# Reordering of the first batch's start-up work: unit order, padding of the stacked keys and queries, and LayerNorm statistics spread over the early units

A Trainium2 kernel in raw Bass, reviewed for correctness before it was run.

## The reference

~~~python
import numpy as np
import jax
import jax.numpy as jnp
def _softmax(x, axis=-1):
    return jax.nn.softmax(x, axis=axis)
def _gelu(x):
    return jax.nn.gelu(x, approximate=True)
def _silu(x):
    return jax.nn.silu(x)
def _sigmoid(x):
    return jax.nn.sigmoid(x)
def _layernorm(x, axis=-1, eps=1e-05):
    m = jnp.mean(x, axis=axis, keepdims=True)
    v = jnp.var(x, axis=axis, keepdims=True)
    return (x - m) / jnp.sqrt(v + eps)
def _scatter_add(tgt, idx, src, axis=0):
    return tgt.at[idx].add(src)
def _segment_sum(src, seg, n):
    return jax.ops.segment_sum(src, seg, n)
kernel_name = 'mk_flamingo_gated_d1_seqx_r4_ea3924'
def setup_inputs(seed: int=0):
    np.random.seed(seed)
    _w = jnp.asarray
    def _rec_inputs():
        import jax
        import jax.numpy as jnp
        _rk = jax.random.key(seed)
        x = -0.0002928 + 1 * jax.random.normal(jax.random.fold_in(_rk, 1), (4, 512, 256), jnp.float32)
        _lenS = 512 - jax.random.randint(jax.random.fold_in(_rk, 7), (4,), 0, max(1, 512 // 4) + 1, jnp.int32)
        _lenS2 = 512 - jax.random.randint(jax.random.fold_in(_rk, 8), (4,), 0, max(1, 512 // 4) + 1, jnp.int32)
        _ctx_1024P = jax.random.normal(jax.random.fold_in(_rk, 11), (4, 16, 256), jnp.float32)
        _ctx_1024c = jax.random.dirichlet(jax.random.fold_in(_rk, 511), 0.3 * jnp.ones((16,), jnp.float32), (4, 512))
        _ctx_1024t = jnp.einsum('bsk,bkd->bsd', _ctx_1024c, _ctx_1024P)
        _ctx_1024t = _ctx_1024t * jax.lax.rsqrt(jnp.mean(jnp.square(_ctx_1024t)) + 1e-12) * 0.953939
        ctx_1024 = -1.39393e-06 + 0.999914 * (_ctx_1024t + 0.3 * jax.random.normal(jax.random.fold_in(_rk, 611), (4, 512, 256), jnp.float32))
        _g = jax.random.normal(jax.random.fold_in(_rk, 9001), (2, 1), jnp.float32)
        _g = jnp.sign(_g) * jnp.maximum(jnp.abs(_g), 1.0) + (_g == 0) * 1.0
        g_xattn = _g[0]
        g_ffn = _g[1]
        return (x, ctx_1024, g_xattn, g_ffn)
    x, ctx_1024, g_xattn, g_ffn = _rec_inputs()
    def _L0_xattn_setup():
        import jax, jax.numpy as jnp
        import numpy as np
        B, TQ, TK = (2, 512, 512)
        X_TO_DIM = 256
        X_FROM_DIM = 256
        HIDDEN = 256
        H = 16
        DH = HIDDEN // H
        key = jax.random.key(seed)
        ks = jax.random.split(key, 10)
        s = 0.02
        return {'x_to': jax.random.normal(ks[0], (B, TQ, X_TO_DIM), dtype=jnp.float32), 'x_from': jax.random.normal(ks[1], (B, TK, X_FROM_DIM), dtype=jnp.float32), 'Wq': jax.random.normal(ks[2], (H, X_TO_DIM, DH), dtype=jnp.float32) * s, 'bq': jax.random.normal(ks[3], (H, DH), dtype=jnp.float32) * s, 'Wk': jax.random.normal(ks[4], (H, X_FROM_DIM, DH), dtype=jnp.float32) * s, 'bk': jax.random.normal(ks[5], (H, DH), dtype=jnp.float32) * s, 'Wv': jax.random.normal(ks[6], (H, X_FROM_DIM, DH), dtype=jnp.float32) * s, 'bv': jax.random.normal(ks[7], (H, DH), dtype=jnp.float32) * s, 'Wo': jax.random.normal(ks[8], (HIDDEN, HIDDEN), dtype=jnp.float32) * s, 'bo': jax.random.normal(ks[9], (HIDDEN,), dtype=jnp.float32) * s}
    _L0_xattn_all = _L0_xattn_setup()
    _L0_xattn_in = {k: v for k, v in _L0_xattn_all.items() if k in ('Wq', 'bq', 'Wk', 'bk', 'Wv', 'bv', 'Wo', 'bo')}
    del _L0_xattn_all
    def _L0_ffn_setup():
        import jax, jax.numpy as jnp
        import numpy as np
        NUM_EXPERTS = 8
        TOP_K = 2
        key = jax.random.key(seed)
        ks = jax.random.split(key, 5)
        B, L, E, H, N = (2, 512, 256, 512, NUM_EXPERTS)
        return {'x': jax.random.normal(ks[0], (B, L, E), dtype=jnp.float32), 'gate_kernel': jax.random.normal(ks[1], (E, N), dtype=jnp.float32) / np.sqrt(E), 'w0_kernel': jax.random.normal(ks[2], (N, E, H), dtype=jnp.float32) / np.sqrt(E), 'w1_kernel': jax.random.normal(ks[3], (N, E, H), dtype=jnp.float32) / np.sqrt(E), 'wo_kernel': jax.random.normal(ks[4], (N, H, E), dtype=jnp.float32) / np.sqrt(H)}
    _L0_ffn_all = _L0_ffn_setup()
    _L0_ffn_in = {k: v for k, v in _L0_ffn_all.items() if k in ('gate_kernel', 'w0_kernel', 'w1_kernel', 'wo_kernel')}
    del _L0_ffn_all
    return {'x': x, 'ctx_1024': ctx_1024, 'g_xattn': g_xattn, 'g_ffn': g_ffn, 'L0_xattn_Wq': _L0_xattn_in['Wq'], 'L0_xattn_bq': _L0_xattn_in['bq'], 'L0_xattn_Wk': _L0_xattn_in['Wk'], 'L0_xattn_bk': _L0_xattn_in['bk'], 'L0_xattn_Wv': _L0_xattn_in['Wv'], 'L0_xattn_bv': _L0_xattn_in['bv'], 'L0_xattn_Wo': _L0_xattn_in['Wo'], 'L0_xattn_bo': _L0_xattn_in['bo'], 'L0_ffn_gate_kernel': _L0_ffn_in['gate_kernel'], 'L0_ffn_w0_kernel': _L0_ffn_in['w0_kernel'], 'L0_ffn_w1_kernel': _L0_ffn_in['w1_kernel'], 'L0_ffn_wo_kernel': _L0_ffn_in['wo_kernel']}
def reference(x, ctx_1024, g_xattn, g_ffn, L0_xattn_Wq, L0_xattn_bq, L0_xattn_Wk, L0_xattn_bk, L0_xattn_Wv, L0_xattn_bv, L0_xattn_Wo, L0_xattn_bo, L0_ffn_gate_kernel, L0_ffn_w0_kernel, L0_ffn_w1_kernel, L0_ffn_wo_kernel):
    import jax
    import jax.numpy as jnp
    def _L0_xattn_ref(x_to, x_from, Wq, bq, Wk, bk, Wv, bv, Wo, bo):
        import jax, jax.numpy as jnp
        import numpy as np
        B, TQ, TK = (2, 512, 512)
        X_TO_DIM = 256
        X_FROM_DIM = 256
        HIDDEN = 256
        H = 16
        DH = HIDDEN // H
        q = jnp.einsum('btf,hfd->bhtd', x_to, Wq) + bq[None, :, None, :]
        k = jnp.einsum('bsf,hfd->bhsd', x_from, Wk) + bk[None, :, None, :]
        v = jnp.einsum('bsf,hfd->bhsd', x_from, Wv) + bv[None, :, None, :]
        scores = jnp.einsum('bhtd,bhsd->bhts', q, k) / jnp.sqrt(jnp.float32(DH))
        attn = jax.nn.softmax(scores, axis=-1)
        out = jnp.einsum('bhts,bhsd->bhtd', attn, v)
        concat = jnp.transpose(out, (0, 2, 1, 3)).reshape(out.shape[0], out.shape[2], H * DH)
        return concat @ Wo.T + bo
    def _L0_ffn_ref(x, gate_kernel, w0_kernel, w1_kernel, wo_kernel):
        import jax, jax.numpy as jnp
        import numpy as np
        NUM_EXPERTS = 8
        TOP_K = 2
        B, L, E = x.shape
        gate_logits = jnp.einsum('ble,en->bln', x, gate_kernel)
        top_k_weights, top_k_indices = jax.lax.top_k(gate_logits, TOP_K)
        softmax_probs = jax.nn.softmax(top_k_weights.astype(jnp.float32), axis=-1)
        weights = jnp.zeros_like(gate_logits)
        b_idx = jnp.arange(B)[:, None, None]
        l_idx = jnp.arange(L)[:, None]
        weights = weights.at[b_idx, l_idx, top_k_indices].set(softmax_probs)
        layer_w0 = jnp.einsum('ble,neh->blnh', x, w0_kernel)
        layer_w1 = jnp.einsum('ble,neh->blnh', x, w1_kernel)
        layer_mult = jax.nn.silu(layer_w0) * layer_w1
        intermediate = jnp.einsum('blnh,nhe->blne', layer_mult, wo_kernel)
        output = jnp.einsum('blne,bln->ble', intermediate, weights)
        return output
    x = x + jnp.tanh(g_xattn[0]) * _L0_xattn_ref(_layernorm(x, axis=-1), ctx_1024, L0_xattn_Wq, L0_xattn_bq, L0_xattn_Wk, L0_xattn_bk, L0_xattn_Wv, L0_xattn_bv, L0_xattn_Wo, L0_xattn_bo)
    x = x + jnp.tanh(g_ffn[0]) * _L0_ffn_ref(_layernorm(x, axis=-1), L0_ffn_gate_kernel, L0_ffn_w0_kernel, L0_ffn_w1_kernel, L0_ffn_wo_kernel)
    return x
_drawn_inputs = setup_inputs
def setup_inputs(seed=0):
    import zlib
    import numpy as np
    out = dict(_drawn_inputs(seed))
    spreads = {}
    factors = {'L0_xattn_Wq': 8.0,
     'L0_xattn_bq': 8.0,
     'L0_xattn_Wk': 4.507,
     'L0_xattn_bk': 8.0,
     'L0_xattn_bv': 2.699}
    for name, (base, spread) in spreads.items():
        noise = np.random.default_rng([zlib.crc32(name.encode()), seed]).standard_normal(out[name].shape)
        drawn = base * np.exp(spread * noise) if base else spread * noise
        out[name] = jnp.asarray(drawn.astype(out[name].dtype))
    for name, factor in factors.items():
        out[name] = (out[name] * factor).astype(out[name].dtype)
    return out
~~~

## The kernel before

This version passed the check below.

Parts that the change does not touch are left out, as marked.

~~~python
import concourse.bass as bass
from concourse import mybir
from contextlib import ExitStack
F32 = mybir.dt.float32
F16 = mybir.dt.float16
I32 = mybir.dt.int32
U32 = mybir.dt.uint32
ALU = mybir.AluOpType
ACT = mybir.ActivationFunctionType
AX_X = mybir.AxisListType.X
P = 128
EPS = 1e-5
WSCALE = 16.0
MSCALE = 256.0
def program(nc, x, ctxT, g_xattn, g_ffn, wq, bq, wk, bk, wv, bv, woT, bo, gate, w0, w1, wo, out):
    TOKENS, D = x.shape
    B, _, S = ctxT.shape
    KD = D // P
    TT = S // P
    TILES = TOKENS // P
    H = 16
    DH = D // H
    G = 4
    NG = H // G
    VW = DH + 1
    KS_ROWS = 3 * DH
    SLOTS = NG * TT
    _, NE = gate.shape
    HID = w0.shape[2]
    KH = HID // P
    REGION = TOKENS
    NT = (2 * TOKENS + NE * (P - 1)) // P
    SPARE = (NE - 1) * REGION + NT * P
    SCORE_SCALE = 1.0 / (float(DH) ** 0.5 * WSCALE * WSCALE)
    with ExitStack() as ctx:
        def sb(name, shape, dt):
            return ctx.enter_context(nc.sbuf_tensor(name, shape, dt))
        def psum(name, shape, dt=F32):
            return ctx.enter_context(nc.psum_tensor(name, shape, dt))
        def sem(name):
            return ctx.enter_context(nc.semaphore(name))
        ident = sb("ident", [P, P], F32)
        pad = sb("pad", [P, 1], F32)
        WE = sb("WE", [P, NE, 6, KD * HID], F16)
        last_expert = WE[:, NE - 1, :, :].rearrange("p a n -> p (a n)")
        X = sb("X", [P, TILES, D], F32)
# ... lines 47 to 67 left out
        QS = last_expert[:, 0:4096].rearrange("p (h s) -> p h s", h=H // 2)
        KS = sb("KS", [P, H // 2, 2, S], F16)
        V = sb("V", [P, 2, TT, H, VW], F32)
        mx = sb("mx", [P, 2, TT, G], F32)
        mrow = sb("mrow", [G, NG, S], F16)
        E = sb("E", [P, 4, 2, S], F32)
        OT = sb("OT", [P, 2, S], F32)
# ... lines 75 to 107 left out
        tile_s = sb("tile_s", [1, NT], I32)
        slots_f = sb("slots_f", [P, 2, TILES], F32)
        Ef = E[:, :, :, :].rearrange("p a b n -> p (a b n)")
        xg = Ef[:, 0:512].rearrange("p (b d) -> p b d", b=2)
# ... lines 112 to 121 left out
        rows_d = nc.dram_tensor("rows_by_token", (TOKENS + P, D), F32, kind="Internal").ap()
        slot_d = nc.dram_tensor("entry_by_slot", (SPARE, 2), I32, kind="Internal").ap()
        SC = psum("SC", [P, 2, 2, S])
        PV = psum("PV", [P, S])
        NB = 3
        WB = psum("WB", [P, NB, 512])
        HB = SC
        TX, TM, YB = WB[:, 0, :], WB[:, 1, :], (WB[:, 2, :], PV)
        s_x0 = sem("x_first_batch_loaded")
        s_x = sem("x_other_batches_loaded")
        s_wk = sem("key_weights_loaded")
        s_wq = sem("query_weights_loaded")
# ... lines 134 to 138 left out
        s_vone = sem("value_ones_set")
        s_qpad = sem("query_rows_padded")
        s_pad = sem("zero_made")
        s_kpad = sem("key_rows_padded")
        s_zpad = sem("other_heads_rows_cleared")
        s_wh = sem("weight_high_parts_made")
# ... lines 145 to 147 left out
        s_tanh = sem("gains_tanh_made")
        s_stats = sem("variances_ready")
        s_sqrt = sem("deviations_ready")
        s_xn = sem("rows_normalised")
        s_xbo = sem("output_bias_added")
        s_fill = sem("work_bank_filled")
# ... lines 154 to 188 left out
        NL = 4
        s_ids = [sem(f"tile_entries_loaded{i}") for i in range(NL)]
        s_xg = [sem(f"tile_rows_gathered{i}") for i in range(2)]
        s_tx = sem("tile_turned")
        s_xs = sem("tile_split")
        s_h = sem("hidden_sums_done")
        s_silu = sem("silu_done")
        s_mid = sem("middle_done")
        s_tm = sem("middle_turned")
        s_ms = sem("middle_split")
        s_y = sem("expert_output_done")
        s_ysb = sem("expert_output_copied")
        s_base = sem("attention_result_stored")
        s_add = sem("expert_output_added")
        slot_units = {s: [] for s in range(-1, B * SLOTS + 12)}
        def place(s, *unit):
            slot_units[s].append(unit)
        for b in range(B):
            base = SLOTS * (b - 1)
            at = (lambda o: -1) if b == 0 else (lambda o: base + o)
            if b == 0:
                for c in range(2):
                    place(-1, "k", b, c)
            for k in range(KD):
                place(at(0 + k), "xt", b, k)
            for c in range(2):
                if b:
                    place(at(2 + c), "k", b, c)
                place(at(2 + c), "q", b, c)
            for h in range(2):
                place(at(4 + h), "v", b, h)
        early = {(0, 0): (-1, -1), (0, 1): (0, 2), (0, 2): (2, 5), (0, 3): (5, 8)}
        for b in range(B):
            for g in range(NG):
                home = SLOTS * b + 4 * g
                first, last = early.get((b, g), (home - 10, home - 7))
                for n in range(TT * G):
                    place(first + (last - first + 1) * n // (TT * G), "max", b, g, n // G, n % G)
                place(last, "mt", b, g)
                place(home + 5, "ot", b, g)
        for b in range(B):
            end = SLOTS * (b + 1)
            for c in range(2):
                place(end + 4, "at", b, c)
            for h in range(2):
                place(end + 5, "wo", b, h)
            for k in range(KD):
                place(end + 7, "xt2", b, k)
            place(end + 8, "gate", b)
            place(end + 10, "rank", b)
        order = [u for s in sorted(slot_units) for u in slot_units[s]]
        number = {u: n for n, u in enumerate(order)}
        def emptied(eng, *unit):
            eng.wait_ge(s_free, number[unit] + 1)
# ... lines 243 to 252 left out
        def _(sp):
            xr = x.rearrange("(t p) d -> p t d", p=P)
            sp.dma_start(stage[:, 1, :, :], wk.rearrange("(k p) n -> p k n", p=P)).then_inc(s_wk, 16)
            sp.dma_start(X[:, 0:TT, :], xr[:, 0:TT, :]).then_inc(s_x0, 16)
            sp.dma_start(stage[:, 0, :, :], wq.rearrange("(k p) n -> p k n", p=P)).then_inc(s_wq, 16)
            for n, v in enumerate((bq, bk)):
                sp.dma_start(bq_s[:, n, :], v).then_inc(s_qkbias, 16)
            for n, w in ((2, wv), (3, woT)):
                sp.dma_start(stage[:, n, :, :], w.rearrange("(k p) n -> p k n", p=P)).then_inc(s_w2, 16)
            sp.dma_start(X[:, TT:TILES, :], xr[:, TT:TILES, :]).then_inc(s_x, 16)
            for t, v in ((bv_b, bv), (bo_b, bo)):
                sp.dma_start(t[:, :], v.rearrange("(a n) -> a n", a=1).broadcast_to([P, D])).then_inc(s_small, 16)
            sp.dma_start(g32[:, :, :], gate.rearrange("(k p) n -> p k n", p=P)).then_inc(s_gate, 16)
            for n, v in enumerate((g_xattn, g_ffn)):
                sp.dma_start(gains[:, n:n + 1], v.rearrange("(a n) -> a n", a=1).broadcast_to([P, 1])).then_inc(s_small, 16)
            def stack(t, b, g):
                if b:
                    sp.wait_ge(s_score, 2 * (SLOTS * (b - 1) + TT * (g + 1)))
                elif g == 0:
                    sp.wait_ge(*(s_qpad, 2) if t == 0 else (s_kpad, 1))
                    sp.wait_ge(s_zpad, 2)
                if g == 0:
                    emptied(sp, "qk"[t], b, 1)
                for r in range(2):
                    i = 2 * g + r
                    for o, part in enumerate(((0, 0, 1), (0, 1, 0))[t]):
                        rows = slice(64 * r + DH * o, 64 * r + DH * (o + 1))
                        to = QS[rows, 2 * g:2 * g + 2, :] if t == 0 else KS[rows, 2 * g:2 * g + 2, r, :]
                        sp.dma_start(to, nat[DH * i:DH * i + DH, t, part, :, :]).then_inc(s_stack[g], 16)
            def stack_keys(b, g):
                stack(1, b, g)
            def stack_queries(b, g):
                stack(0, b, g)
            def maxima(b, g):
                emptied(sp, "mt", b, g)
                for r in range(2):
                    row = 64 * r + KS_ROWS
                    sp.dma_start(QS[row:row + 1, 2 * g:2 * g + 2, :],
                                 mrow[2 * r:2 * r + 2, g, :]).then_inc(s_mrow[g], 16)
            def store_rows(b, g):
# ... lines 293 to 306 left out
            for b in range(B):
                jobs.append((SLOTS * (b + 1) + 7, 2, store_rows, b, 0))
                jobs.append((SLOTS * (b + 1) + 8, 3, store_base, b, 0))
                for g in range(NG):
                    home = SLOTS * b + 4 * g
                    jobs.append((home - 12 if b else -4 + 0.6 * g, 0, stack_keys, b, g))
                    jobs.append((home - 12 if b else -3 + 0.6 * g, 0.5, stack_queries, b, g))
                    jobs.append((early.get((b, g), (0, home - 7))[1], 1, maxima, b, g))
            for _, _, job, b, g in sorted(jobs, key=lambda j: (j[0], j[1], j[3], j[4])):
                job(b, g)
            def load_entries(i, lane):
                at = sp.value_load(tile_s[0:1, bass.ds(i, 1)], min_val=0, max_val=SPARE - P)
                if since(i, NL):
                    sp.wait_ge(s_ids[lane], (i - lane) * (16 // NL))
                sp.dma_start(filled[:, bass.ds(i, 1), :], slot_d[bass.ds(at, P), :].rearrange(
                    "p (a c) -> p a c", a=1)).then_inc(s_ids[lane], 16)
            sp.wait_ge(s_idput, 16 * 2 * TILES)
            sp.wait_ge(s_tiles, 1)
            for i in range(NL):
# ... lines 326 to 329 left out
                    load_entries(i + lane, lane)
            for i in range(whole, NT):
                load_entries(i, i % NL)
            sp.wait_ge(s_base, 16 * B)
            sp.wait_ge(s_add, 16 * NT)
        @block.gpsimd
        def _(pool):
            steps = [0]
            def step(ins):
                steps[0] += 1
                ins.then_inc(s_pool, 1)
                pool.wait_ge(s_pool, steps[0])
            pool.dma_start(c32[:, :, :], ctxT[0].rearrange("(k p) s -> p k s", p=P)).then_inc(s_ctx, 16)
            nc.gpsimd.memset(pad[:, :], 0.0).then_inc(s_pad, 1)
            step(nc.gpsimd.memset(ident[:, :], 0.0))
            nc.gpsimd.affine_select(out=ident[:, :], in_=ident[:, :], compare_op=ALU.not_equal, fill=1.0,
                                    base=0, pattern=[[-1, P]], channel_multiplier=1).then_inc(s_ident, 1)
            pool.wait_ge(s_ident, 1)
            def pad_keys():
                step(nc.gpsimd.memset(KS[32:64, :, 0, :], -MSCALE))
                nc.gpsimd.memset(KS[96:128, :, 1, :], -MSCALE).then_inc(s_kpad, 1)
                pool.wait_ge(s_kpad, 1)
            def constants():
                step(nc.gpsimd.memset(ones[:, :], 1.0))
                step(nc.gpsimd.memset(earlier[:, :], 1.0))
                step(nc.gpsimd.affine_select(out=earlier[:, :], in_=earlier[:, :], compare_op=ALU.is_gt, fill=0.0,
                                             base=0, pattern=[[1, P]], channel_multiplier=-1))
                step(nc.gpsimd.iota(iota_e[:, :], pattern=[[1, NE]], base=0, channel_multiplier=0,
                                    allow_small_or_imprecise_dtypes=True))
                step(nc.gpsimd.iota(iota_t[:, :], pattern=[[1, NT]], base=0, channel_multiplier=0,
                                    allow_small_or_imprecise_dtypes=True))
                step(nc.gpsimd.iota(next_slot[:, :], pattern=[[REGION, NE]], base=0, channel_multiplier=0,
                                    allow_small_or_imprecise_dtypes=True))
                nc.gpsimd.iota(entry[:, :, :, 0], pattern=[[P, TILES], [0, 2]], base=0,
                               channel_multiplier=1).then_inc(s_const, 1)
            def load_part(n):
                e, m = divmod(n, 3)
                src = (w0, w1, wo)[m][e]
                pool.dma_start(part_stage(n).rearrange("p (k n) -> p k n", n=src.shape[1]),
                               src.rearrange("(k p) n -> p k n", p=P)).then_inc(s_we[n % 2], 16)
            def low_part(n):
                e, m = divmod(n, 3)
                if n == 0:
                    pool.wait_ge(s_wl, 3)
                    load_part(0)
                    load_part(1)
                pool.wait_ge(s_w16, n + 1)
                nc.gpsimd.tensor_tensor(WE[:, e, 2 * m + 1, :], part_stage(n), WE[:, e, 2 * m, :],
                                        ALU.subtract).then_inc(s_wsplit, 1)
                pool.wait_ge(s_wsplit, n + 1)
                load_part(n + 2)
            def low_context(b):
                pool.wait_ge(s_cth, b + 1)
                nc.gpsimd.tensor_tensor(ctl[:, :, :], c32[:, :, :], cth[:, :, :], ALU.subtract).then_inc(s_ctsplit, 1)
                if b + 1 < B:
                    pool.wait_ge(s_ctsplit, b + 1)
                    pool.dma_start(c32[:, :, :], ctxT[b + 1].rearrange("(k p) s -> p k s", p=P)).then_inc(s_ctx, 16)
            def output_bias(b):
                pool.wait_ge(s_xn, b + 1)
                if b == 0:
                    pool.wait_ge(s_bias, 1)
                rows = X[:, TT * b:TT * (b + 1), :]
                nc.gpsimd.tensor_tensor(rows, rows, bo_b[:, :].rearrange("p (a d) -> p a d", a=1).broadcast_to([P, TT, D]),
                                        ALU.add).then_inc(s_xbo, 1)
            def place_entries(b):
                pool.wait_ge(s_slot, b + 1)
                if b == 0:
                    pool.wait_ge(s_zero, 16 * 3)
                for t in range(TT * b, TT * (b + 1)):
                    for k in range(2):
                        pool.indirect_dma_start(slot_d[:, :], bass.IndirectOffsetOnAxis(slot[:, k, t:t + 1].bitcast(U32), 0),
                                                entry[:, t, k, :], None).then_inc(s_idput, 16)
            pad_keys()
            low_context(0)
            nc.gpsimd.memset(V[:, :, :, :, :], 1.0).then_inc(s_vone, 1)
            pool.wait_ge(s_vone, 1)
            step(nc.gpsimd.memset(nil, 0.0))
            step(nc.gpsimd.memset(empty, 0))
            nc.gpsimd.iota(slot_no, pattern=[[1, SPARE // P]], base=0, channel_multiplier=SPARE // P).then_inc(s_slotno, 1)
            constants()
            jobs = [(part_slot(n), 0, low_part, n) for n in range(3 * (NE - 1))]
            for b in range(B):
                if b:
                    jobs.append((context_slot(b), 1, low_context, b))
                jobs.append((SLOTS * (b - 1) + 3, 2, output_bias, b))
                if b < B - 1:
                    jobs.append((SLOTS * (b + 1) + 11, 3, place_entries, b))
            for _, _, job, arg in sorted(jobs, key=lambda j: j[0:2]):
                job(arg)
            pool.wait_ge(s_last_low, 1)
            load_part(3 * NE - 1)
            place_entries(B - 1)
            def gather(i):
                pool.wait_ge(s_ids[i % NL], 16 * (i // NL + 1))
                if i >= 2:
                    pool.wait_ge(s_tx, i - 1)
                pool.indirect_dma_start(xg[:, i % 2, :], None, rows_d[:, :], bass.IndirectOffsetOnAxis(
                    filled[:, i, 0:1].bitcast(U32), 0)).then_inc(s_xg[i % 2], 16)
            def scatter(i):
                pool.wait_ge(s_ysb, i + 1)
                if i:
                    pool.wait_ge(s_add, 16 * i)
                pool.indirect_dma_start(out[:, :], bass.IndirectOffsetOnAxis(filled[:, i, 0:1].bitcast(U32), 0),
                                        ysb[:, i % 2, :], None, compute_op=ALU.add).then_inc(s_add, 16)
            pool.wait_ge(s_rows, 16 * B)
            pool.wait_ge(s_base, 16 * B)
            pool.wait_ge(s_pv, B * SLOTS)
            LAG = 6
            for i in range(NT + LAG):
# ... lines 439 to 443 left out
        def _(act):
            def copy_output(act, q):
                act.wait_ge(s_pv, TT * (q + 1))
                if q >= 2:
                    emptied(act, "ot", (q - 2) // NG, (q - 2) % NG)
                nc.scalar.activation(OT[:, q % 2, :], PV[:, :], ACT.Copy).then_inc(s_ot, 1)
            def second_norm(b):
                act.wait_ge(s_stats2, b + 1)
                nc.scalar.activation(sd[:, TT * b:TT * (b + 1)], nw[:, 0, TT * b:TT * (b + 1)], ACT.Sqrt).then_inc(s_sqrt2, 1)
            def choice_exp(b):
                act.wait_ge(s_gap, b + 1)
                nc.scalar.activation(egap[:, :], gap[:, :], ACT.Exp).then_inc(s_egap, 1)
            def high_context(b):
                act.wait_ge(s_ctx, 16 * (b + 1))
                if b:
                    emptied(act, "v", b - 1, 1)
                nc.scalar.activation(cth[:, :, :], c32[:, :, :], ACT.Copy).then_inc(s_cth, 1)
            def high_part(n):
                e, m = divmod(n, 3)
                act.wait_ge(s_we[n % 2], 16 * (n // 2 + 1))
                nc.scalar.activation(WE[:, e, 2 * m, :], part_stage(n), ACT.Copy, scale=WSCALE).then_inc(s_whigh, 1)
                act.wait_ge(s_whigh, n + 1)
                nc.scalar.activation(part_stage(n), part_stage(n), ACT.Copy, scale=WSCALE).then_inc(s_w16, 1)
            def other_head_rows(r):
                if r == 0:
                    act.wait_ge(s_pad, 1)
                rows = slice(64 * (1 - r), 64 * (2 - r))
                nc.scalar.activation(KS[rows, :, r, :], pad[rows, 0:1].rearrange("p (a n) -> p a n", a=1).broadcast_to(
                    [64, H // 2, S]), ACT.Copy).then_inc(s_zpad, 1)
            other_head_rows(0)
            for n, t, loaded in ((0, 1, s_wk), (1, 0, s_wq)):
                act.wait_ge(loaded, 16)
                nc.scalar.activation(wh[:, t, :, :], stage[:, t, :, :], ACT.Copy, scale=WSCALE).then_inc(s_wh, 1)
                if n == 0:
                    high_context(0)
            for n, (lo, hi) in enumerate(((0, TT), (TT, TILES))):
                act.wait_ge(s_stats, n + 1)
                nc.scalar.activation(sd[:, lo:hi], nw[:, 0, lo:hi], ACT.Sqrt).then_inc(s_sqrt, 1)
                if n == 0:
                    other_head_rows(1)
                    act.wait_ge(s_w2, 16 * 2)
                    nc.scalar.activation(wh[:, 2:4, :, :], stage[:, 2:4, :, :], ACT.Copy, scale=WSCALE).then_inc(s_wh, 1)
                    act.wait_ge(s_small, 16 * 4)
                    nc.scalar.activation(tg[:, :], gains[:, :], ACT.Tanh).then_inc(s_tanh, 1)
            high_context(1)
            act.wait_ge(s_zero, 16 * 3)
            parts = {part_slot(n): n for n in range(3 * (NE - 1))}
            contexts = {context_slot(b): b for b in range(2, B)}
            for n in range(2 * B * SLOTS):
                act.wait_ge(s_score, n + 1)
                if n >= 4:
                    act.wait_ge(s_pv, (n - 4) // 2 + 1)
                nc.scalar.activation(E[:, n % 4, :, :], SC[:, n % 2, :, :], ACT.Exp,
                                     scale=SCORE_SCALE).then_inc(s_exp, 1)
                s, half = divmod(n, 2)
                if half == 1 and s % TT == 0 and s:
                    copy_output(act, s // TT - 1)
                if half == 1 and s in contexts:
                    high_context(contexts[s])
                if half == 1 and s in parts:
                    high_part(parts[s])
                if half == 1 and s >= SLOTS and s % SLOTS == 6:
                    second_norm(s // SLOTS - 1)
                if half == 1 and s >= SLOTS and s % SLOTS == 9:
                    choice_exp(s // SLOTS - 1)
            copy_output(act, B * NG - 1)
            for n in range(3):
                act.wait_ge(s_we[(3 * NE - 3 + n) % 2], 16 * ((3 * NE - 3 + n) // 2 + 1))
                if n == 0:
                    emptied(act, "v", B - 1, 1)
                nc.scalar.activation(WE[:, NE - 1, 2 * n, :], part_stage(3 * NE - 3 + n), ACT.Copy,
                                     scale=WSCALE).then_inc(s_last_high, 1)
            second_norm(B - 1)
            choice_exp(B - 1)
            def hidden(i, par):
                act.wait_ge(s_h, i + 1)
                if since(i, 2):
                    act.wait_ge(s_mid, i - 1)
                nc.scalar.activation(silu[:, par, :], HB[:, par, 0, :], ACT.Silu, scale=1.0 / WSCALE).then_inc(s_silu, 1)
            def output(i, par):
                act.wait_ge(s_y, i + 1)
                if since(i, 2):
                    act.wait_ge(s_add, i * 16 - 16)
                nc.scalar.activation(ysb[:, par, :], YB[par][:, 0:D], ACT.Copy,
                                     scale=filled[:, bass.ds(i, 1), 1].bitcast(F32)).then_inc(s_ysb, 1)
            def expert_step(i, par):
                if not (isinstance(i, int) and i >= NT):
                    hidden(i, par)
                if since(i, 2):
                    output(i - 2, par)
            for i in range(4):
                expert_step(i, i % 2)
            with act.Fori(4, NT - 1, 2) as i:
                for o in range(2):
                    expert_step(i + o, o)
# ... lines 539 to 541 left out
        def _(dve):
            steps = [0]
            def step(ins):
                steps[0] += 1
                ins.then_inc(s_dve, 1)
                dve.wait_ge(s_dve, steps[0])
            def stats(lo, hi, ready):
                for t in range(lo, hi):
                    last = nc.vector.bn_stats(st6[:, t, :], X[:, t, :])
                step(last)
                for t in range(lo, hi):
                    last = nc.vector.bn_aggr(mv[:, t, :], st6[:, t, :])
                step(last)
                nc.vector.tensor_scalar(nw[:, 0, lo:hi], mv[:, lo:hi, 1], EPS, None, ALU.add).then_inc(ready, 1)
            def inverse_deviation(lo, hi, s_root, n):
                dve.wait_ge(s_root, n)
                v, a, r = nw[:, 0, lo:hi], nw[:, 1, lo:hi], rstd[:, lo:hi]
                step(nc.vector.reciprocal(r, sd[:, lo:hi]))
                step(nc.vector.tensor_tensor(a, r, r, ALU.mult))
                step(nc.vector.tensor_tensor(a, a, v, ALU.mult))
                step(nc.vector.tensor_scalar(a, a, -0.5, 1.5, ALU.mult, ALU.add))
                step(nc.vector.tensor_tensor(r, r, a, ALU.mult))
            def normalise(b, ready):
                if ready is s_xn2:
                    dve.wait_ge(s_fill, number["xt", min(b + 2, B - 1), 1] + 1)
                    stored = b
                else:
                    if b:
                        dve.wait_ge(s_fill, number["xt", b - 1, 1] + 1)
                    stored = b - 2
                if stored > 0:
# ... lines 573 to 581 left out
            def split(high, low, src):
                step(nc.vector.tensor_copy(high, src))
                return nc.vector.tensor_tensor(low, src, high, ALU.subtract)
            def low_weights(which, n):
                dve.wait_ge(s_wh, n)
                nc.vector.scalar_tensor_tensor(out=wl[:, which, :, :].rearrange("p a k n -> p (a k n)"),
# ... lines 588 to 595 left out
            def choose(b, src, n):
# ... lines 597 to 602 left out
                for t in range(TT):
                    last = nc.vector.max(m8[:, t, :], lg[:, t, :])
                step(last)
                nc.vector.tensor_tensor(gap[:, :], m8[:, :, 1], m8[:, :, 0], ALU.subtract).then_inc(s_gap, 1)
# ... lines 607 to 636 left out
            def list_tiles():
                emptied(dve, "rank", B - 1)
                one = slice(0, 1)
                step(nc.vector.scalar_tensor_tensor(out=cnt[:, :], in0=iota_e[:, :], scalar=-float(REGION),
                                                    in1=next_slot[:, :], op0=ALU.mult, op1=ALU.add))
# ... lines 642 to 653 left out
                step(nc.vector.tensor_tensor(
                    before[:, 0, :, :], cum[one, side, 0:NE - 1].rearrange("p (a e) -> p a e", a=1).broadcast_to(wide),
                    iota_t[:, :].rearrange("p (t a) -> p t a", a=1).broadcast_to(wide), ALU.is_le))
                step(nc.vector.tensor_tensor(
                    before[:, 1, :, :], before[:, 0, :, :],
                    ntile[one, 0:NE - 1].rearrange("p (a e) -> p a e", a=1).broadcast_to(wide), ALU.mult))
                step(nc.vector.reduce_sum(tile_f[:, 0:2, :], before[:, :, :, :], AX_X))
                nc.vector.tensor_copy(tile_e[:, :], tile_f[:, 0, :])
                step(nc.vector.tensor_tensor(tile_f[:, 2, :], iota_t[:, :], tile_f[:, 1, :], ALU.subtract))
                step(nc.vector.tensor_scalar(tile_f[:, 2, :], tile_f[:, 2, :], float(P), None, ALU.mult))
                nc.vector.scalar_tensor_tensor(out=tile_s[:, :], in0=tile_f[:, 0, :], scalar=float(REGION),
                                               in1=tile_f[:, 2, :], op0=ALU.mult, op1=ALU.add).then_inc(s_tiles, 1)
            nc.vector.memset(PV[:, :], 0.0).then_inc(s_pz, 1)
            dve.wait_ge(s_x0, 16)
            stats(0, TT, s_stats)
            dve.wait_ge(s_qkbias, 16 * 2)
            step(nc.vector.tensor_scalar(bq_s[:, :, :], bq_s[:, :, :], WSCALE, None, ALU.mult))
            low_weights(slice(1, 2), 1)
            for row in (32, 96):
                nc.vector.memset(QS[row:row + 32, :, :], 0.0).then_inc(s_qpad, 1)
            def other_preparations():
                dve.wait_ge(s_slotno, 1)
                nc.vector.tensor_scalar(empty[:, :, 0], slot_no, P - 1, TOKENS, ALU.bitwise_and,
                                        ALU.bitwise_or).then_inc(s_empty, 1)
                dve.wait_ge(s_tanh, 1)
                step(nc.vector.tensor_scalar(tg16[:, :], tg[:, :], 1.0 / WSCALE, None, ALU.mult))
                nc.vector.tensor_scalar(bo_b[:, :], bo_b[:, :], tg[:, 0:1], None, ALU.mult).then_inc(s_bias, 1)
                dve.wait_ge(s_gate, 16)
                step(nc.vector.tensor_scalar(gh[:, :, :], g32[:, :, :], WSCALE, None, ALU.mult))
                nc.vector.scalar_tensor_tensor(out=gl[:, :, :].rearrange("p k n -> p (k n)"),
                                               in0=g32[:, :, :].rearrange("p k n -> p (k n)"), scalar=WSCALE,
                                               in1=gh[:, :, :].rearrange("p k n -> p (k n)"),
                                               op0=ALU.mult, op1=ALU.subtract).then_inc(s_gsplit, 1)
                dve.wait_ge(s_const, 1)
            for n, u in enumerate(order):
                kind, b = u[0], u[1]
                if kind == "xt" and u[2] == 0 and b:
                    normalise(b, s_xn)
                if u == ("xt", 0, 0):
                    inverse_deviation(0, TT, s_sqrt, 1)
                    normalise(0, s_xn)
                    low_weights(slice(0, 1), 2)
                if u == ("v", 0, 0):
                    low_weights(slice(2, 4), 3)
                if u == ("max", 0, 0, 0, 0):
                    other_preparations()
                if kind == "max" and u[2:] == (0, 0, 0) and b == 0:
                    dve.wait_ge(s_x, 16)
                    stats(TT, TILES, s_stats)
                    inverse_deviation(TT, TILES, s_sqrt, 2)
                if b == B - 1 and (kind, u[-1]) in (("at", 0), ("wo", 0), ("xt2", 0)):
                    last_low(("at", "wo", "xt2").index(kind))
                if kind == "xt2" and u[2] == 0:
                    inverse_deviation(TT * b, TT * (b + 1), s_sqrt2, b + 1)
                    normalise(b, s_xn2)
                dve.wait_ge(s_fill, n + 1)
                src = bank(n)
                if kind in ("xt", "at", "xt2") and n:
                    dve.wait_ge(s_free, n)
                if kind == "xt":
                    last = split(xth[:, u[2], :], xtl[:, u[2], :], src)
                elif kind in "qk":
                    t, c = "qk".index(kind), u[2]
                    if b and t == 1 and c == 0:
                        for g in range(NG):
                            dve.wait_ge(s_stack[g], 16 * 12 * b)
                    high, low = nat[:, t, 0, c, :], nat[:, t, 1, c, :]
# ... lines 721 to 723 left out
                elif kind == "v":
                    if b == 0:
                        dve.wait_ge(s_vone, 1)
                        dve.wait_ge(s_small, 16 * 4)
                    if b >= 2 and u[2] == 0:
                        dve.wait_ge(s_pv, SLOTS * (b - 1))
                    for tt in range(2):
                        last = nc.vector.scalar_tensor_tensor(
                            out=V[:, b % 2, 2 * u[2] + tt, :, 0:DH],
                            in0=src[:, D * tt:D * (tt + 1)].rearrange("p (h d) -> p h d", h=H), scalar=1.0 / WSCALE,
                            in1=bv_b[:, :].rearrange("p (h d) -> p h d", h=H), op0=ALU.mult, op1=ALU.add)
                elif kind == "max":
                    _, _, g, tt, j = u
                    last = nc.vector.reduce_max(mx[:, g % 2, tt, (j % 2) * 2 + j // 2:(j % 2) * 2 + j // 2 + 1],
                                                src, AX_X)
                elif kind == "mt":
                    g = u[2]
                    if b:
                        dve.wait_ge(s_mrow[g], 32 * b)
                    if b:
                        last = nc.vector.scalar_tensor_tensor(out=mrow[:, g, :], in0=WB[0:G, n % NB, :],
                                                              scalar=1.0 / MSCALE, in1=mrow[:, g, :],
                                                              op0=ALU.mult, op1=ALU.add)
                    else:
                        last = nc.vector.tensor_scalar(mrow[:, g, :], WB[0:G, n % NB, :], 1.0 / MSCALE, None, ALU.mult)
                elif kind == "ot":
                    g = u[2]
                    o = src.rearrange("p (t j w) -> p t j w", t=TT, j=G)
                    if b and g == 0:
                        dve.wait_ge(s_fill, number["at", b - 1, 1] + 1)
                    if b or g:
                        emptied(dve, "ot", b - (g == 0), (g - 1) % NG)
                    step(nc.vector.reciprocal(rec[:, :, :], o[:, :, :, DH]))
                    last = nc.vector.tensor_tensor(
                        att[:, :, G * DH * g:G * DH * (g + 1)].rearrange("p t (j d) -> p t j d", j=G),
                        o[:, :, :, 0:DH],
                        rec[:, :, :].rearrange("p t (j a) -> p t j a", a=1).broadcast_to([P, TT, G, DH]), ALU.mult)
                elif kind == "at":
                    last = split(ath[:, u[2], :], atl[:, u[2], :], src)
                elif kind == "wo":
# ... lines 764 to 775 left out
                last.then_inc(s_free, 1)
                if kind == "wo" and u[2] == 1:
                    dve.wait_ge(s_free, n + 1)
                    stats(TT * b, TT * (b + 1), s_stats2)
            list_tiles()
            def tile_split(i, par):
# ... lines 782 to 799 left out
            def expert_step(i, par):
                if not (isinstance(i, int) and i >= NT - 1):
                    tile_split(i + 1, 1 - par)
                if since(i, 1):
# ... lines 804 to 815 left out
        def _(pe):
# ... lines 817 to 821 left out
            def unit(u):
# ... lines 823 to 829 left out
                if kind == "xt":
                    pe.wait_ge(s_xn, b + 1)
                    for t in range(TT):
                        last = nc.tensor.transpose(dst[:, P * t:P * (t + 1)], xn[:, t, P * u[2]:P * (u[2] + 1)], ident[:, :])
# ... lines 834 to 1003 left out
_NAMES = ["x", "ctxT", "g_xattn", "g_ffn", "wq", "bq", "wk", "bk", "wv", "bv", "woT", "bo", "gate", "w0", "w1", "wo"]
def kernel(x, ctx_1024, g_xattn, g_ffn, L0_xattn_Wq, L0_xattn_bq, L0_xattn_Wk, L0_xattn_bk, L0_xattn_Wv, L0_xattn_bv,
# ... lines 1006 to 1012 left out
    B, S, D = x.shape
    H, _, DH = L0_xattn_Wq.shape
    heads = [2 * (2 * (i // 2) + c) + i % 2 for c in range(2) for i in range(H // 2)]
    def columns(w, order):
        return packed(np.asarray(w)[order].transpose(1, 0, 2).reshape(D, H * DH))
    arrays = {
# ... lines 1019 to 1031 left out
    aps = [nc.dram_tensor(f"in_{n}", arrays[n].shape, mb.dt.from_np(arrays[n].dtype), kind="ExternalInput").ap()
           for n in _NAMES]
    out = nc.dram_tensor("out", (B * S + P, D), mb.dt.float32, kind="ExternalOutput").ap()
# ... lines 1035 to 1038 left out
~~~

## The change

The change shortens the path to the first scores. Batch 0's rows are normalised and turned before its keys are projected, and the key and query padding is cut into two pieces that fit between other work. The statistics of batches 1 to 3 are taken one batch at a time beside the `v` units and the first `max` unit. The remaining preparations and the inverse deviations of those batches move behind the first group's `mt` unit, off the critical path.

~~~diff
--- before.py
+++ after.py
@@ -205,13 +205,13 @@
             slot_units[s].append(unit)
         for b in range(B):
             base = SLOTS * (b - 1)
             at = (lambda o: -1) if b == 0 else (lambda o: base + o)
+            for k in range(KD):
+                place(at(0 + k), "xt", b, k)
             if b == 0:
                 for c in range(2):
                     place(-1, "k", b, c)
-            for k in range(KD):
-                place(at(0 + k), "xt", b, k)
             for c in range(2):
                 if b:
                     place(at(2 + c), "k", b, c)
                 place(at(2 + c), "q", b, c)
@@ -268,9 +268,9 @@
             def stack(t, b, g):
                 if b:
                     sp.wait_ge(s_score, 2 * (SLOTS * (b - 1) + TT * (g + 1)))
                 elif g == 0:
-                    sp.wait_ge(*(s_qpad, 2) if t == 0 else (s_kpad, 1))
+                    sp.wait_ge(*(s_qpad, 2) if t == 0 else (s_kpad, 2))
                     sp.wait_ge(s_zpad, 2)
                 if g == 0:
                     emptied(sp, "qk"[t], b, 1)
                 for r in range(2):
@@ -344,12 +344,11 @@
             step(nc.gpsimd.memset(ident[:, :], 0.0))
             nc.gpsimd.affine_select(out=ident[:, :], in_=ident[:, :], compare_op=ALU.not_equal, fill=1.0,
                                     base=0, pattern=[[-1, P]], channel_multiplier=1).then_inc(s_ident, 1)
             pool.wait_ge(s_ident, 1)
-            def pad_keys():
-                step(nc.gpsimd.memset(KS[32:64, :, 0, :], -MSCALE))
-                nc.gpsimd.memset(KS[96:128, :, 1, :], -MSCALE).then_inc(s_kpad, 1)
-                pool.wait_ge(s_kpad, 1)
+            def pad_keys(r):
+                nc.gpsimd.memset(KS[64 * r + 32:64 * r + 64, :, r, :], -MSCALE).then_inc(s_kpad, 1)
+                pool.wait_ge(s_kpad, r + 1)
             def constants():
                 step(nc.gpsimd.memset(ones[:, :], 1.0))
                 step(nc.gpsimd.memset(earlier[:, :], 1.0))
                 step(nc.gpsimd.affine_select(out=earlier[:, :], in_=earlier[:, :], compare_op=ALU.is_gt, fill=0.0,
@@ -398,10 +397,11 @@
                 for t in range(TT * b, TT * (b + 1)):
                     for k in range(2):
                         pool.indirect_dma_start(slot_d[:, :], bass.IndirectOffsetOnAxis(slot[:, k, t:t + 1].bitcast(U32), 0),
                                                 entry[:, t, k, :], None).then_inc(s_idput, 16)
-            pad_keys()
+            pad_keys(0)
             low_context(0)
+            pad_keys(1)
             nc.gpsimd.memset(V[:, :, :, :, :], 1.0).then_inc(s_vone, 1)
             pool.wait_ge(s_vone, 1)
             step(nc.gpsimd.memset(nil, 0.0))
             step(nc.gpsimd.memset(empty, 0))
@@ -476,9 +476,9 @@
                 nc.scalar.activation(wh[:, t, :, :], stage[:, t, :, :], ACT.Copy, scale=WSCALE).then_inc(s_wh, 1)
                 if n == 0:
                     high_context(0)
             for n, (lo, hi) in enumerate(((0, TT), (TT, TILES))):
-                act.wait_ge(s_stats, n + 1)
+                act.wait_ge(s_stats, hi // TT)
                 nc.scalar.activation(sd[:, lo:hi], nw[:, 0, lo:hi], ACT.Sqrt).then_inc(s_sqrt, 1)
                 if n == 0:
                     other_head_rows(1)
                     act.wait_ge(s_w2, 16 * 2)
@@ -668,10 +668,14 @@
             stats(0, TT, s_stats)
             dve.wait_ge(s_qkbias, 16 * 2)
             step(nc.vector.tensor_scalar(bq_s[:, :, :], bq_s[:, :, :], WSCALE, None, ALU.mult))
             low_weights(slice(1, 2), 1)
-            for row in (32, 96):
-                nc.vector.memset(QS[row:row + 32, :, :], 0.0).then_inc(s_qpad, 1)
+            def pad_queries(r):
+                nc.vector.memset(QS[64 * r + 32:64 * r + 64, :, :], 0.0).then_inc(s_qpad, 1)
+            pad_queries(0)
+            inverse_deviation(0, TT, s_sqrt, 1)
+            normalise(0, s_xn)
+            low_weights(slice(0, 1), 2)
             def other_preparations():
                 dve.wait_ge(s_slotno, 1)
                 nc.vector.tensor_scalar(empty[:, :, 0], slot_no, P - 1, TOKENS, ALU.bitwise_and,
                                         ALU.bitwise_or).then_inc(s_empty, 1)
@@ -688,19 +692,20 @@
             for n, u in enumerate(order):
                 kind, b = u[0], u[1]
                 if kind == "xt" and u[2] == 0 and b:
                     normalise(b, s_xn)
-                if u == ("xt", 0, 0):
-                    inverse_deviation(0, TT, s_sqrt, 1)
-                    normalise(0, s_xn)
-                    low_weights(slice(0, 1), 2)
+                if u == ("k", 0, 1):
+                    pad_queries(1)
+                if u == ("q", 0, 0):
+                    low_weights(slice(2, 4), 3)
                 if u == ("v", 0, 0):
-                    low_weights(slice(2, 4), 3)
-                if u == ("max", 0, 0, 0, 0):
+                    dve.wait_ge(s_x, 16)
+                early_stats = [("v", 0, 0), ("v", 0, 1), ("max", 0, 0, 0, 0)]
+                if u in early_stats:
+                    t = TT * (early_stats.index(u) + 1)
+                    stats(t, t + TT, s_stats)
+                if n and order[n - 1] == ("mt", 0, 0):
                     other_preparations()
-                if kind == "max" and u[2:] == (0, 0, 0) and b == 0:
-                    dve.wait_ge(s_x, 16)
-                    stats(TT, TILES, s_stats)
                     inverse_deviation(TT, TILES, s_sqrt, 2)
                 if b == B - 1 and (kind, u[-1]) in (("at", 0), ("wo", 0), ("xt2", 0)):
                     last_low(("at", "wo", "xt2").index(kind))
                 if kind == "xt2" and u[2] == 0:
~~~

## The check

The check is the build for the chip, then a run in the instruction-level simulator with its race detector on. The run must end, and the outputs must be finite and agree with the reference within bounds. The ways it can end:

A. it passes
B. a data race: two accesses to the same memory (SBUF, PSUM or DRAM) that nothing orders, a PSUM bank conflict among them
C. a semaphore race: a wait that different increments can meet, or an increment or clear that is not ordered with a wait and can change what the wait sees
D. deadlock or hang: instructions wait on each other for ever, whether the build finds the cycle, the simulator stops, or the run times out
E. NaN or inf turns up in an output or on the way
F. wrong values: finite, but they differ from the reference by more than the check allows
G. a read of memory that was never written or still holds another tile's data, or an access out of bounds
H. the build refuses the kernel: no space, an operand or instruction that the hardware rules do not allow, or a check of the builder such as low-precision accumulation
I. the chip stops the program with an error

## The review, before the run

**Unit order against the moved inverse deviations (least trusted).**
- `early[(0, 0)]` is `(-1, -1)`, so all sixteen `max` units of group 0 and `("mt", 0, 0)` land in slot -1. Nothing is placed in that slot after them.
- For b = 1, `base = SLOTS * (b - 1)` = 0, so `place(at(0 + k), "xt", b, k)` puts `("xt", 1, 0)` in slot 0. The first placement loop runs before the `max` loop, so this unit is first in that slot.
- The order is therefore ..., `("mt", 0, 0)`, `("xt", 1, 0)`, ...

In VectorE's trip for `("xt", 1, 0)`, two conditions hold. The first in the text is `if kind == "xt" and u[2] == 0 and b: normalise(b, s_xn)`. Only further down comes `if n and order[n - 1] == ("mt", 0, 0):` with `other_preparations()` and `inverse_deviation(TT, TILES, s_sqrt, 2)`. So `normalise(1, s_xn)` is emitted before the only code that writes `rstd[:, 4:16]` for the first norm.

Up to that point only `rstd[:, 0:4]` has been written, by `inverse_deviation(0, TT, s_sqrt, 1)`. The body of `normalise` is partly left out. It must use `rstd` of its own four tiles, since `inverse_deviation` produces nothing else that survives. The visible wait there, `s_fill` for `number["xt", 0, 1] + 1` = 2, does not involve `s_sqrt`.

The old code ran `inverse_deviation(TT, TILES, ...)` before `("max", 0, 0, 0, 0)`, well ahead of `("xt", 1, 0)`. Now columns 4 to 7 are read unwritten, and the simulator holds NaN there. `xn` of batch 1 becomes NaN, then `xth`, the queries, the scores and the output rows. Batches 2 and 3 are normalised later, from valid values.

**Is that also a race?** The later write of `rstd` is on the same engine. The `step` waits inside `other_preparations` come between the read and the write, so the pair is ordered, only the wrong way round.

**Deadlock suspicions.**
- ScalarE's second square root waits for `hi // TT` = 4. `stats` now increments `s_stats` for tiles 0-3, 4-7, 8-11 and 12-15, the last at `("max", 0, 0, 0, 0)`. Everything the earlier units need from ScalarE (`wh`, `cth`, the first root, `s_zpad`) precedes that wait. Safe.
- `low_weights(slice(2, 4), 3)` needs `s_wh` = 3, which ScalarE gives after root 1. Safe.
- `output_bias(0)` on GpSimd holds until `s_bias`, now later. `s_slotno` and `s_const` are raised before the GpSimd jobs start, so there is no cycle.
- `s_empty` also comes later, after `mt(0, 0)`. The DMAs that raise `s_zero` are not shown. If the sync engine waited on `s_empty` before stacking group 0, there would be a cycle. The finely placed stacking jobs make that unlikely.

**Padding.** `pad_keys(0)` and `pad_keys(1)` write rows 32-63 of half 0 and rows 96-127 of half 1, the same regions as before. `s_kpad` reaches 2 and the stacking wait is raised to 2. `pad_queries(0)` and `pad_queries(1)` write the old two ranges, `s_qpad` still reaches 2, and the second runs at `("k", 0, 1)`, before any query stacking. Safe.

**Transposes first.** `xt` waits `s_xn` ≥ 1, and `normalise(0)` now precedes the loop. `s_ident` exists for the identity, though its TensorE wait is in hidden lines. `and n` covers `xt` at n = 0. `low_weights` keeps its order 1, 0, 2-3, so the `s_wl` counts hold.

**Statistics.** `dve.wait_ge(s_x, 16)` precedes the first `stats` on tiles 4-7. The ranges are disjoint in `st6`, `mv` and `nw`, and ScalarE's second square root reads `nw` only after all four counts. Safe.

**Banks, shapes, dtypes.** Bank rotation still follows unit number modulo 3, and no tensor's shape changes.

The fault is a read before the write, and it should show as NaN on the way to the output. A report worded as an unwritten read is the near alternative.

Chances: A 4%, B 4%, C 1%, D 7%, E 47%, F 3%, G 32%, H 1%, I 1%.

Forecast: E

## The result

The version read memory that it had not written, or went out of bounds.

~~~text
RuntimeError: Attempt to read data for sbuf tensor rstd (id: 23) accessed memory that's uninitialized
~~~

## The repair

A later version passed the same check. Against the failing version:

~~~diff
--- before.py
+++ after.py
@@ -685,33 +685,33 @@
                 dve.wait_ge(s_gate, 16)
                 step(nc.vector.tensor_scalar(gh[:, :, :], g32[:, :, :], WSCALE, None, ALU.mult))
                 nc.vector.scalar_tensor_tensor(out=gl[:, :, :].rearrange("p k n -> p (k n)"),
                                                in0=g32[:, :, :].rearrange("p k n -> p (k n)"), scalar=WSCALE,
                                                in1=gh[:, :, :].rearrange("p k n -> p (k n)"),
                                                op0=ALU.mult, op1=ALU.subtract).then_inc(s_gsplit, 1)
                 dve.wait_ge(s_const, 1)
             for n, u in enumerate(order):
                 kind, b = u[0], u[1]
+                if n and order[n - 1] == ("mt", 0, 0):
+                    other_preparations()
+                    inverse_deviation(TT, TILES, s_sqrt, 2)
                 if kind == "xt" and u[2] == 0 and b:
                     normalise(b, s_xn)
                 if u == ("k", 0, 1):
                     pad_queries(1)
                 if u == ("q", 0, 0):
                     low_weights(slice(2, 4), 3)
                 if u == ("v", 0, 0):
                     dve.wait_ge(s_x, 16)
                 early_stats = [("v", 0, 0), ("v", 0, 1), ("max", 0, 0, 0, 0)]
                 if u in early_stats:
                     t = TT * (early_stats.index(u) + 1)
                     stats(t, t + TT, s_stats)
-                if n and order[n - 1] == ("mt", 0, 0):
-                    other_preparations()
-                    inverse_deviation(TT, TILES, s_sqrt, 2)
                 if b == B - 1 and (kind, u[-1]) in (("at", 0), ("wo", 0), ("xt2", 0)):
                     last_low(("at", "wo", "xt2").index(kind))
                 if kind == "xt2" and u[2] == 0:
                     inverse_deviation(TT * b, TT * (b + 1), s_sqrt2, b + 1)
                     normalise(b, s_xn2)
                 dve.wait_ge(s_fill, n + 1)
                 src = bank(n)
                 if kind in ("xt", "at", "xt2") and n:
                     dve.wait_ge(s_free, n)
~~~

## Which parts matter

Each of these was run through the same check:

- only the part of the repair at lines 694 to 694 (from `if kind == "xt" and u[2] == 0 and b:`) of the failing version: failed with a data race ("RaceCondition: Single-core race (core 0) / WRITE(bo_b) without proper synchronization with prior op READ(bo_b) which is Pool instruction #25, but this WRITE is only synchronized with Pool instructions through #24. / Prior Instruction I-628 :  PL TensorTensor wait:S[biases_scaled]>=1 out=[dt.float32@X_set:[[4096, 128], [1, 1024]]] in=[dt.float32@X_set:[[4096, 128], [1, 1024]], dt.float32@bo_b_set:[[256, 128], [0, 4], [1, 256]]] op=AluOpType.add  update:S[output_bias_added]++1")
- only the part of the repair at lines 706 to 708 (from `if n and order[n - 1] == ("mt", 0, 0):`) of the failing version: read memory that it had not written, or went out of bounds, as before

## Why

**The fault.** In VectorE's loop over `order`, the trip that first needs the later batches' inverse deviations calls for them before it makes them. Two conditions are true in the same trip, and their text order is the order of the instructions:

- `if kind == "xt" and u[2] == 0 and b:` with `normalise(b, s_xn)` comes first.
- `if n and order[n - 1] == ("mt", 0, 0):` with `other_preparations()` and `inverse_deviation(TT, TILES, s_sqrt, 2)` comes below it.

**Which trip it is.** With TT = 4, G = 4 and KD = 2, slot -1 holds two `xt`, two `k`, two `q`, two `v`, sixteen `max` units and one `mt`. These are 25 units, numbered 0 to 24. The entry `(0, 0): (-1, -1)` puts the `max` units and `("mt", 0, 0)` last in that slot, so `("mt", 0, 0)` is number 24.

For b = 1, `base = SLOTS * (b - 1)` is 0, and the first placement loop runs before the `max` loop. So `("xt", 1, 0)` opens slot 0 as number 25. In that trip `order[n - 1]` is `("mt", 0, 0)`, and the unit is also an `xt` with k = 0 and b = 1.

**How the message arises.** Before trip 25 the only write of `rstd` is `inverse_deviation(0, TT, s_sqrt, 1)`, which covers columns 0 to 3. `normalise(1, s_xn)` needs the deviations of tiles 4 to 7. Its visible wait, on `s_fill` for `number["xt", 0, 1] + 1` = 2, does not concern `rstd`. The simulator refuses the read: "Attempt to read data for sbuf tensor rstd (id: 23) accessed memory that's uninitialized". The version before made all later deviations at `("max", 0, 0, 0, 0)`, which is number 8 in the new order, well ahead of 25.

**The repair.** It moves the three lines above the `normalise` test, so trip 25 runs `other_preparations()`, then `inverse_deviation(TT, TILES, s_sqrt, 2)`, then `normalise(1, s_xn)`. This is a cure: the value is computed from the real variances before it is read.

The two parts were run alone, and neither suffices.

- Only removing the lower copy leaves nothing that writes `rstd[:, 4:16]` for the first norm, and the same failure comes back.
- Only adding the upper copy leaves both copies, so `other_preparations()` runs twice in trip 25. The second run multiplies `bo_b` by the gain again. The tool reports that write against GpSimd's read of `bo_b` in the output bias. That read waits for `biases_scaled` ≥ 1, which the first scaling raises, so the reported write is the second one. The unwritten read was not what stopped this run.

Insertion and removal together are one move.

**What has nothing to do with it.** The repair leaves alone the two-piece padding, the wait for `s_kpad` of 2, the early transposes, the split statistics and the `hi // TT` wait. All of them are in the version that passed.

**Not settled.** The message names no instruction and no column, and the body of `normalise` is partly left out. That columns 4 to 7 are the ones read follows from the order of calls. Leaving the block in place and moving `normalise` below it should serve equally (not run).

## On a chip

It would do harm on a chip: the Trainium skill's page "PSUM — Partial Sum Buffer" says VectorE's queue is strict FIFO, so the read would come before the write there too. Batch 1's rows would be scaled by whatever bytes lie in `rstd`, and its queries and outputs would normally be wrong; this rests on that page and the code, and no chip run is shown.

## The review in hindsight

The review named the cause and chose another letter. The step that decided the cause was placing `("xt", 1, 0)` directly after `("mt", 0, 0)`, then reading the two `if` tests in text order: "`normalise(1, s_xn)` is emitted before the only code that writes `rstd[:, 4:16]` for the first norm". The tool's message names that same tensor.

"Now columns 4 to 7 are read unwritten" was right. The step that went wrong came after it: "it should show as NaN on the way to the output". This assumed that the read would succeed and only its value would be noticed.

The question was how the version fails first. The read of `rstd` by `normalise(1, s_xn)` comes before any value computed from it, and the review's own words describe a read of never-written memory. That order already favoured G, which got 32% against 47% for E.

## What to carry to other kernels

When preparation is moved to a later trip of a generated unit loop, find the first trip that consumes each value it makes. If producer and consumer fall in the same trip, compare their order in the loop body. A condition on the previous unit fires in the next unit's trip, so it must stand above everything in that trip that needs its result. Move such a block whole: here a second copy left behind scaled a shared buffer again and raced with its reader.
